# A change to a kernel

A Trainium2 kernel in raw Bass for eight cores. Each change is traced through the code before it is run; then its result is given, and at the end why.

## The inputs

From the reference program:

~~~python
kernel_name = 'mk_adaln_d1_jaxref_2048_691d61'
~~~

The reference program's inputs, by name, type and shape, before any split over the cores:

~~~text
L0_attn_x: float32 [4, 2048, 2048]
L0_attn_Wq: float32 [2048, 2048]
L0_attn_Wk: float32 [2048, 2048]
L0_attn_Wv: float32 [2048, 2048]
L0_attn_Wg: float32 [2048, 48]
L0_attn_Wo: float32 [2048, 2048]
L0_ffn_w_gating: float32 [2, 2048, 8192]
L0_ffn_w_linear: float32 [8192, 2048]
L0_c: float32 [4, 2048]
L0_wmod: float32 [2048, 12288]
~~~

## The kernel

This version passes the check below. Parts that the changes do not touch are left out, as marked.

~~~python
import numpy as np
import ml_dtypes
import concourse.bass as bass
import concourse.mybir as mybir
from concourse.bass_utils import run_bass_kernel_spmd
F32 = mybir.dt.float32
BF16 = mybir.dt.bfloat16
U8 = mybir.dt.uint8
ALU = mybir.AluOpType
AF = mybir.ActivationFunctionType
AX = mybir.AxisListType
BF = ml_dtypes.bfloat16
H, HD, D, NT, OT = 16, 128, 2048, 2048, 1024
NDC = 16
NHC = 64
KAPPA = float(HD) ** -0.5
INVIS = -2097152.0
THR_MIN = -1048576.0
CUR = 4194304.0
KEEP = 2.0 ** 127
EPS = 1e-5
def _cmp_row(b):
    return 32 * (b // 8) + 16 + b % 8
def _blocks(s):
    own = [2 * j + s for j in range(8)]
    oth = [2 * j for j in range(8)] if s == 1 else [15] + [2 * j - 1 for j in range(1, 8)]
    return own, oth
def _perm_ids(s):
    own, oth = _blocks(s)
    return np.concatenate([np.arange(b * 128, b * 128 + 128) for b in own + oth])
def _consts_for_parity(s):
    perm = _perm_ids(s)
# ... lines 33 to 37 left out
    c["cosk"] = np.tile(ck, (2, 1)).astype(BF)
# ... lines 39 to 56 left out
    Z = np.zeros((128, 128), np.float32)
# ... lines 58 to 60 left out
    c["tri"] = (KEEP * (tk <= tq).astype(np.float32)).astype(BF)
    return c
MOD_ORDER = [x for dc in range(16) for x in (16 + dc, dc)] + list(range(32, 96))
def _stage(ins):
    x = np.asarray(ins["L0_attn_x"], dtype=np.float32)
    def f32(n):
        return np.asarray(ins[n], np.float32)
    qkv = np.stack([f32("L0_attn_W" + n).reshape(16, 128, 16, 128) for n in "qkv"])
    wm = f32("L0_wmod").reshape(16, 128, 96, 128)[:, :, MOD_ORDER, :]
# ... lines 70 to 82 left out
    for core in range(8):
# ... lines 84 to 90 left out
        m["cT"] = np.ascontiguousarray(f32("L0_c")[b].reshape(16, 128).T)
        maps.append(m)
    return maps
def _slots():
    out = []
    for g in range(2):
        c0 = 4 * g
        for o in (0, 8):
            out.append((g, [(o + c0, 0, 512, 0)]))
        for o in (0, 8):
            out.append((g, [(o + c0 + 1, 128, 384, 0), (o + c0 + 3, 384, 128, 384)]))
        out.append((g, [(c0 + 2, 256, 256, 0), (8 + c0 + 2, 256, 256, 256)]))
        if g == 1:
            for o in (0, 8):
                for c in range(4):
                    out.append((g, [(o + c, 0, 512, 0)]))
    return out
SLOTS = _slots()
NSL = len(SLOTS)
LAST_OF_G = {max(i for i, s in enumerate(SLOTS) if s[0] == g): g for g in range(2)}
BAND = {5 * g + k: [(jl, a, 8 * a + jl) for jl, a in b]
        for g in range(2) for k, b in enumerate([[(0, 0)], [(0, 1)], [(1, 0), (3, 0)],
                                                 [(1, 1), (3, 1)], [(2, 0), (2, 1)]])}
BSEQ = {p: k for k, p in enumerate(sorted(BAND))}
TRI_SEQ = {p: k for k, p in enumerate(p for p in sorted(BAND) if BAND[p][0][1] == 0)}
PV_AT = {4: [("W", 0), ("W", 1), ("W", 2), ("W", 3)], 5: [("W", 4), ("D", 0), ("D", 1)],
         6: [("D", 2), ("D", 3)], 7: [("D", 4)],
         9: [("W", 5), ("W", 6)], 10: [("W", 7), ("W", 8), ("W", 9)],
         11: [("D", 5), ("D", 6)], 12: [("D", 7), ("D", 8)], 13: [("D", 9), ("D", 10)],
         14: [("D", 11), ("D", 12)], 15: [("D", 13)], 16: [("D", 14)], 17: [("D", 15)],
         18: [("D", 16)], 19: [("D", 17)]}
G_END = {0: 7, 1: 19}
PV_FIRST = {3: [("W", 0), ("W", 1)], 4: [("W", 2), ("W", 3)], 5: [("W", 4)],
            7: [("D", 0), ("D", 1)], 8: [("D", 2), ("D", 3), ("D", 4)],
            10: [("W", 5), ("W", 6)], 11: [("W", 7), ("W", 8), ("W", 9)],
            12: [("D", 5), ("D", 6)], 13: [("D", 7), ("D", 8)], 14: [("D", 9), ("D", 10)],
            15: [("D", 11), ("D", 12)], 16: [("D", 13), ("D", 14)], 17: [("D", 15)],
            18: [("D", 16)], 19: [("D", 17)]}
G_END_FIRST = {0: 8, 1: 19}
MASK_AT = {}
for _p in range(NSL):
    MASK_AT.setdefault((2, 3, 4, 4, 5, 6, 7, 8)[_p] if _p < 8 else _p, []).append(_p)
MASK_FIRST = {5: [0], 6: [1, 2], 7: [3, 4], 8: [5, 6, 7, 8]}
MASK_FIRST.update({p: [p] for p in range(9, NSL)})
NP, NM = 8, 8
N_MM = {"Q": 16, "K": 16, "V": 64}
COST = {"Q": 1.0, "K": 1.0, "V": 0.26}
LATE_V = [("V", H - 1, 1), ("V", H - 1, 3)]
LATE_SLOTS = 5
def _long_tiles(h):
    n = h + 1
    if n == H:
        return LATE_V
    qk = [("Q", n, 0), ("Q", n, 1), ("K", n, 0), ("K", n, 1), ("K", n, 2), ("K", n, 3)]
    if n == H - 1:
        return qk + [("V", n, 0), ("V", n, 2)]
    return qk + [("V", n, 0), ("V", n, 1), ("V", n, 2), ("V", n, 3)]
def _small_at(h):
    n = h + 1
    at = {1 if h < H - 1 else LATE_SLOTS + 1: [("VC", h, 0)], 11: [("OT", h, 0)]}
    if h < 12:
        at[3 if h else 8] = [("MG", h, 0)]
        at[9 if h else 12] = [("MG", h, 1)]
    if h == 0:
        at[3] = [("T", 0, 0), ("T", 0, 1)]
    if h >= 1:
        at[5] = [("OT", h - 1, 1)]
    if n < H:
        at[14] = [("SC", n, 0)]
        at[17] = [("T", n, 0), ("T", n, 1)]
    return at
MG_OF = [("MG", c * 24 // 64 // 2, c * 24 // 64 % 2) for c in range(64)]
MG_BLOCKS = {t: [c for c in range(64) if MG_OF[c] == t] for t in MG_OF}
def _pace(h):
    tiles = _long_tiles(h)
    slow = 2 if h == H - 2 else 1
    costs = [COST[t[0]] * (slow if t[0] == "V" else 1) for t in tiles for _ in range(N_MM[t[0]])]
    ends = [int(x) for x in np.cumsum([N_MM[t[0]] for t in tiles])]
    total = sum(costs)
    nsl = NSL if h < H - 1 else LATE_SLOTS
    counts, done_at, i, acc = [], {}, 0, 0.0
    for p in range(NSL):
        n0 = i
        while i < len(costs) and (acc < total * (p + 1) / nsl - 1e-6 or p >= nsl - 1):
            acc += costs[i]
            i += 1
        counts.append(i - n0)
        done_at[p] = [t for t, en in zip(tiles, ends) if n0 < en <= i]
    return counts, done_at
PACE = [_pace(h) for h in range(H)]
SMALL = [_small_at(h) for h in range(H)]
START_TILES = [("Q", 0, 0), ("Q", 0, 1), ("K", 0, 0), ("K", 0, 1), ("K", 0, 2), ("K", 0, 3),
               ("V", 0, 0), ("V", 0, 1), ("GT", 0, 0), ("V", 0, 2), ("V", 0, 3),
               ("SC", 0, 0)]
PE_ORDER = list(START_TILES)
for _h in range(H):
    for _p in range(NSL):
        PE_ORDER.append(("S", _h, _p))
        PE_ORDER += SMALL[_h].get(_p, [])
        PE_ORDER += PACE[_h][1][_p]
PE_ORDER.append(("OT", H - 1, 1))
F_TILES = [t for t in PE_ORDER if t[0] != "S"]
F_NO = {t: i for i, t in enumerate(F_TILES)}
ACT_KINDS = ("Q", "K", "V", "VC", "OT", "T", "GT", "SC")
DVE_KINDS = ("MG", "SC")
ACT_NO, DVE_NO = {}, {}
for _t in F_TILES:
    if _t[0] in ACT_KINDS:
        ACT_NO[_t] = len(ACT_NO) + 1
    if _t[0] in DVE_KINDS:
        DVE_NO[_t] = len(DVE_NO) + 1
START_BANK = {("K", 0, 0): 0, ("K", 0, 1): 1, ("K", 0, 2): 2, ("K", 0, 3): 3,
              ("Q", 0, 0): 4, ("Q", 0, 1): 5}
F_BANK, F_BEFORE = {}, {}
_kf, _ks, _held = 0, 0, {}
for _t in PE_ORDER:
    if _t in START_BANK:
        F_BANK[_t] = START_BANK[_t]
    elif _t[0] in ("Q", "K", "V"):
        F_BANK[_t] = 6 + _kf % 2
        _kf += 1
    else:
        F_BANK[_t] = 4 + _ks % 2
        _ks += 1
    F_BEFORE[_t] = _held.get(F_BANK[_t])
    _held[F_BANK[_t]] = _t
def _rope_pos(h):
    at = {}
    for p in range(NSL):
        for t in PACE[h][1][p]:
            if t[0] in "QK" and t[2] % 2 == 1:
                at.setdefault(min(p + 2, NSL - 1), []).append(
                    0 if t[0] == "Q" else 1 + t[2] // 2)
    return at
WO_EARLY, WO_FROM = 6, 12
WO_COUNT = [0 if p < WO_FROM else WO_EARLY * 16 * (p - WO_FROM + 1) // (NSL - WO_FROM)
            - WO_EARLY * 16 * (p - WO_FROM) // (NSL - WO_FROM) for p in range(NSL)]
_cum = [sum(WO_COUNT[:p + 1]) for p in range(NSL)]
WO_DONE = {p: [u for u in range(WO_EARLY) if (_cum[p - 1] if p else 0) < 16 * (u + 1) <= _cum[p]]
           for p in range(NSL)}
_ot = F_BANK[("OT", H - 1, 1)]
WO_BANK = [6 + u % 2 if u < 8 else (9 - _ot, _ot, 6, 7)[u % 4] for u in range(32)]
WO_PRIOR = [max([v for v in range(u) if WO_BANK[v] == WO_BANK[u]], default=None) for u in range(32)]
STAT_AT = {}
_v = 0
for _u in range(8, 32):
    STAT_AT[_u] = []
    for _ in range(2):
        if _v <= _u - 2:
            STAT_AT[_u].append(_v)
            _v += 1
STAT_AT[32] = list(range(_v, 32))
UP_ORDER = [(hc, hf) for hf in range(2) for hc in range(4)] + \
           [(hc, hf) for hc in range(4, NHC) for hf in range(2)]
UP_NO = {u: k for k, u in enumerate(UP_ORDER)}
MOD_SLOT = [i % 8 for i in range(32)] + [(0, 1, 8, 9)[i % 4] for i in range(64)]
MOD_AFTER = {3: 0, 6: 1, 9: 2, 12: 3, 15: 4}
MOD_VAL, MOD_PRIOR = [], []
_cnt, _lastin = {}, {}
for _i, _s in enumerate(MOD_SLOT):
    _cnt[_s] = _cnt.get(_s, 0) + 16
    MOD_VAL.append(_cnt[_s])
    MOD_PRIOR.append(_lastin.get(_s))
    _lastin[_s] = _i
def build_nc():
    nc = bass.Bass("TRN2", target_bir_lowering=False)
    def din(name, shape, dt=F32):
        return nc.dram_tensor(name, list(shape), dt, kind="ExternalInput").ap()
    xtok = din("xtok", (NT, D))
    xoT = din("xoT", (128, NDC, OT))
    wqkv = din("wqkv", (H, 128, 3, NDC, 128))
    wo = din("wo", (NDC, 128, NDC, 128))
    wg = din("wg", (128, NDC, 48))
    wu = din("wu", (NHC, 128, 2, NDC, 128))
    wl = din("wl", (NDC, 128, NHC, 128))
    wmod = din("wmod", (96, 128, NDC, 128))
    cT = din("cT", (128, 16))
    cos_c = din("cosk", (128, NT), BF16)
    sin_c = din("sink", (128, NT), BF16)
    ident_c = din("ident", (128, 128), BF16)
    am_c = din("ameans", (128, 256), BF16)
    cmpadd_c = din("cmpadd", (128, 256), BF16)
    curadd_c = din("curadd", (128, 256), BF16)
    swam_c = din("swam", (128, 1024), BF16)
    tri_c = din("tri", (128, 128), BF16)
    outT = nc.dram_tensor("outT", [D, OT], F32, kind="ExternalOutput").ap()
    x2_dr = nc.dram_tensor("x2_dr", [128, NDC, OT], F32, kind="Internal").ap()
# ... lines 278 to 301 left out
    o_done, cmp_rdy, cmb, cmb_k = sem("o_done"), sem("cmp_rdy"), sem("cmb"), sem("cmb_k")
    rope_mul, rope_done, kc_rdy = sem("rope_mul"), sem("rope_done"), sem("kc_rdy")
    pc_rdy, rank_k, tin_rdy = sem("pc_rdy"), sem("rank_k"), sem("tin_rdy")
    wo_ps, x2_rdy, x2b_rdy, sq_rdy, sq_free = (
# ... lines 306 to 312 left out
    AMAX = 210688
    arena = nc.alloc_sbuf_tensor("ARENA", [128, AMAX], U8)
    PS = nc.alloc_psum_tensor("PS", [128, 8, 512], F32)
    def V_(off, shape, dt):
        per = int(np.prod(shape[1:])) * mybir.dt.size(dt)
        assert off % 32 == 0 and off + per <= AMAX, (off, per)
        ap = arena[0:shape[0], off:off + per].bitcast(dt)
        if len(shape) > 2:
            names = [f"d{i}" for i in range(1, len(shape))]
            ap = ap.rearrange("p (" + " ".join(names) + ") -> p " + " ".join(names),
                              **{n: shape[i + 1] for i, n in enumerate(names)})
        return ap
    A, B, C, DD = 0, 65536, 131072, 163840
    hT = V_(A, [128, NDC, NT], BF16)
# ... lines 327 to 363 left out
    PW = V_(SC0 + 10496, [128, 4, 2, 128], BF16)
    SM = SC0 + 12800
# ... lines 366 to 378 left out
    XN_OFF = [B + 12288, B + 16384, B + 20480, B + 57472]
    xn = [V_(o, [128, D], BF16) for o in XN_OFF]
    WM_OFF = [DD + 16384 + 4096 * i for i in range(4)] + [B + 45184, B + 28672, B + 49280, B + 53376]
    WM_OFF += [C + 12288, C + 28672]
    wm_sb = [V_(o, [128, NDC, 128], BF16) for o in WM_OFF]
    WO_OFF = [DD + 16384, DD + 20480, A, A + 4096] + [A + 4096 * dc for dc in range(4, NDC)]
# ... lines 385 to 398 left out
    WL_OFF = [DD + 8192 * i for i in range(4)] + [C + 8192 * i for i in range(4)]
    wl_sb = [V_(o, [128, 32, 128], BF16) for o in WL_OFF]
    x2r = V_(SC0, [128, 2, OT], F32)
    def act_at(hc):
        return act_lo[:, hc, :] if hc < 32 else act_hi[:, hc - 32, :]
    def bank(b):
        return PS[:, b, :]
    OALL = PS[:, 0:4, :]
    NF = len(F_TILES)
    def sync_program(e):
        e.dma_start(out=csb, in_=cT).then_inc(c0_ld, 16)
        e.dma_start(out=ident, in_=ident_c).then_inc(c0_ld, 16)
        def load_x(t):
            if t >= 4:
                e.wait_ge(xn_rdy, t - 3)
            e.dma_start(out=x_sb[:, t % 4, :], in_=xtok[t * 128:(t + 1) * 128, :]
                        ).then_inc(x_ld[t % 4], 16)
# ... lines 416 to 421 left out
        def load_xo(dc):
            e.dma_start(out=x2[:, dc, :], in_=xoT[:, dc, :]).then_inc(xo_ld[dc], 16)
        def swap(p):
            h, i = p // 3, p % 3
            second = ("Q", h, 1) if i == 0 else ("K", h, 2 * i - 1)
            e.wait_ge(f_evA, ACT_NO[second])
            if p >= 2:
                e.wait_ge(rope_done, p - 1)
            e.dma_start(out=swp[0:64, p % 2, :], in_=raw[64:128, p % 2, :]
                        ).then_inc(sw_ld[p % 2], 16)
            e.dma_start(out=swp[64:128, p % 2, :], in_=raw[0:64, p % 2, :]
                        ).then_inc(sw_ld[p % 2], 16)
# ... lines 434 to 439 left out
                swap(3 * h + i)
        e.wait_ge(f_full, F_NO[("V", H - 1, 3)] + 1)
        for dc in range(3, 6):
            load_xo(dc)
        e.wait_ge(s_full, NSL * (H - 1))
        load_xo(6)
        e.wait_ge(s_full, NSL * H)
        load_xo(7)
        load_xo(8)
        e.wait_ge(f_full, NF)
        for dc in range(9, NDC):
            load_xo(dc)
        for u in range(32):
            hf, dc = u // 16, u % 16
            e.wait_ge(x2_rdy, u + 1)
            e.dma_start(out=x2_dr[:, dc, hf * 512:(hf + 1) * 512],
                        in_=x2[:, dc, hf * 512:(hf + 1) * 512]).then_inc(x2_st, 16)
        e.wait_ge(x2_st, 32 * 16)
        e.wait_ge(h2_rdy, 32)
        outv = outT.rearrange("(c p) t -> p c t", p=128)
        def load_x2r(dc):
            if dc >= 2:
                e.wait_ge(out_st[dc % 2], 16 * (dc // 2))
            e.dma_start(out=x2r[:, dc % 2, :], in_=x2_dr[:, dc, :]).then_inc(x2r_ld[dc % 2], 16)
        load_x2r(0)
        load_x2r(1)
        for dc in range(NDC):
            e.wait_ge(res_rdy, 2 * dc + 2)
            e.dma_start(out=outv[:, dc, :], in_=x2r[:, dc % 2, :]).then_inc(out_st[dc % 2], 16)
            if dc + 2 < NDC:
                load_x2r(dc + 2)
        e.wait_ge(out_st[0], 16 * 8)
        e.wait_ge(out_st[1], 16 * 8)
    def gpsimd_program(e):
        def load_mod(c):
            if c >= 36:
                e.wait_ge(f_full, F_NO[MG_OF[c - 36]] + 1)
            elif MOD_PRIOR[c] is not None:
                e.wait_ge(gm_done, MOD_PRIOR[c] + 1)
            e.dma_start(out=wm_sb[MOD_SLOT[c]], in_=wmod[c]).then_inc(wm_ld[MOD_SLOT[c]], 16)
        def load_qkv(h):
            for part in range(3):
                e.dma_start(out=wqkv_sb[:, h % 2, part], in_=wqkv[h, :, part]
                            ).then_inc(w_ld[h % 2][part], 16)
        for c in range(8):
            load_mod(c)
        load_qkv(0)
        e.dma_start(out=wg_sb, in_=wg).then_inc(wg_ld, 16)
        for c in range(8, 32):
            load_mod(c)
        e.wait_ge(xt_full, 64)
        e.wait_ge(rope_done, 2)
        load_qkv(1)
        for h in range(H):
            for c in MG_BLOCKS.get(("MG", h, 0), ()):
                load_mod(32 + c)
            if h + 2 < H:
                e.wait_ge(f_full, F_NO[("V", h, 3)] + 1)
                load_qkv(h + 2)
            for c in MG_BLOCKS.get(("MG", h, 1), ()):
                load_mod(32 + c)
        def load_wo(dc):
            e.dma_start(out=wo_sb[dc], in_=wo[dc]).then_inc(wo_ld[dc], 16)
        e.wait_ge(f_full, F_NO[MG_OF[63]] + 1)
        for dc in range(2):
            load_wo(dc)
        e.wait_ge(f_full, F_NO[("V", H - 1, 3)] + 1)
        for dc in range(2, NDC):
            load_wo(dc)
        def load_up(hc):
            e.dma_start(out=wu_sb[:, hc % 4], in_=wu[hc]).then_inc(wu_ld[hc % 4], 16)
        e.wait_ge(rope_done, 3 * H)
        load_up(0)
        e.wait_ge(f_full, NF)
        load_up(1)
        e.wait_ge(wo_ps, 18)
        load_up(2)
        load_up(3)
        def load_down(u):
            dc, part = u // 2, u % 2
            e.dma_start(out=wl_sb[u % 8], in_=wl[dc, :, part * 32:(part + 1) * 32, :]
                        ).then_inc(wl_ld[u % 8], 16)
        for hc in range(4, NHC):
            e.wait_ge(up_ps, UP_NO[(hc - 4, 1)] + 1)
            load_up(hc)
        for u in range(4):
            e.wait_ge(up_ps, UP_NO[(60 + u, 1)] + 1)
            load_down(u)
        for u in range(4, 32):
            if u >= 8 and u % 2 == 0:
                e.wait_ge(wl_used, (u - 8) // 2 + 1)
            elif u >= 8:
                e.wait_ge(dn_ps, u - 7)
            load_down(u)
    def tensor_program(e):
        def bank_free(t):
            b = F_BEFORE[t]
            if b is not None and b[0] == "S":
                e.wait_ge(p_rdy, b[1] * NSL + b[2] + 1)
            if b in ACT_NO:
                e.wait_ge(f_evA, ACT_NO[b])
            if b in DVE_NO:
                e.wait_ge(f_evV, DVE_NO[b])
        def proj_tile(t):
            kind, n, i = t
            bank_free(t)
            part = 0 if kind == "Q" else 1
            e.wait_ge(w_ld[n % 2][part], 16 * (n // 2 + 1))
            for dc in range(NDC):
                mm = e.matmul(bank(F_BANK[t]), wqkv_sb[:, n % 2, part, dc, :],
                              hT[:, dc, i * 512:(i + 1) * 512],
                              start=(dc == 0), stop=(dc == NDC - 1))
                if dc == NDC - 1:
                    mm.then_inc(f_full, 1)
                yield mm
        def v_tile(t):
# ... lines 556 to 558 left out
            for k in range(4):
                c = 4 * i + k
                for dc in range(NDC):
                    mm = e.matmul(bank(F_BANK[t])[:, k * 128:(k + 1) * 128],
                                  hT[:, dc, c * 128:(c + 1) * 128],
                                  wqkv_sb[:, n % 2, 2, dc, :],
                                  start=(dc == 0), stop=(dc == NDC - 1))
                    if k == 3 and dc == NDC - 1:
                        mm.then_inc(f_full, 1)
                    yield mm
        def vc_tile(t):
            h = t[1]
            bank_free(t)
            e.wait_ge(f_evA, ACT_NO[("V", h, 3)])
            for c in range(16):
                mm = e.matmul(bank(F_BANK[t])[:, 0:128], am[:, 118 - _cmp_row(2 * c):246 - _cmp_row(2 * c)],
                              V_sb[:, h % 2, c, 0:128], start=(c == 0), stop=(c == 15))
                if c == 15:
                    mm.then_inc(f_full, 1)
                yield mm
        def ot_tile(t):
            _, h, g = t
            bank_free(t)
            for jl in range(4):
                e.wait_ge(cmb, 8 * h + 4 * g + jl + 1)
                mm = e.matmul(bank(F_BANK[t])[:, jl * 128:(jl + 1) * 128],
                              o_sb[:, g, jl, :], ident, start=True, stop=True)
                if jl == 3:
                    mm.then_inc(f_full, 1)
                yield mm
        def sc_tile(t):
            n = t[1]
            bank_free(t)
            e.wait_ge(kc_rdy, 2 * n + 2)
            for j in range(8):
                yield e.matmul(bank(F_BANK[t])[:, j * 32:(j + 1) * 32],
                               Q_sb[:, n % 2, j * 128:(j + 1) * 128], kcmp[:, n % 2, :],
                               start=(j == 0), stop=False)
            yield e.matmul(bank(F_BANK[t])[:, 0:256], ident, cmpadd,
                           start=False, stop=True).then_inc(f_full, 1)
        def t_tile(t):
            _, n, i = t
            bank_free(t)
            e.wait_ge(tin_rdy, 3 * n + 3)
            for k in range(4):
                mm = e.matmul(bank(F_BANK[t])[:, k * 128:(k + 1) * 128],
                              Tin[:, 4 * i + k, :], ident, start=True, stop=True)
                if k == 3:
                    mm.then_inc(f_full, 1)
                yield mm
        def mg_tile(t):
            bank_free(t)
            blocks = MG_BLOCKS[t]
            for k, c in enumerate(blocks):
                e.wait_ge(wm_ld[MOD_SLOT[32 + c]], MOD_VAL[32 + c])
                for dc in range(NDC):
                    mm = e.matmul(bank(F_BANK[t])[:, k:k + 1], wm_sb[MOD_SLOT[32 + c]][:, dc, :],
                                  silu[:, dc:dc + 1], start=(dc == 0), stop=(dc == NDC - 1))
                    if k == len(blocks) - 1 and dc == NDC - 1:
                        mm.then_inc(f_full, 1)
                    yield mm
        def wo_tile(u):
# ... lines 621 to 628 left out
            elif u == 8:
                e.wait_ge(p_rdy, NSL * H)
            else:
                e.wait_ge(f_evA, ACT_NO[("OT", H - 1, 1)])
# ... lines 633 to 640 left out
        TILE = {"Q": proj_tile, "K": proj_tile, "V": v_tile, "VC": vc_tile, "OT": ot_tile,
                "SC": sc_tile, "T": t_tile, "MG": mg_tile}
        def xt_tile(t):
            e.wait_ge(xn_rdy, t + 1)
            for i in range(4):
                b = 4 * t + i
                if b >= 6 and b % 2 == 0:
                    e.wait_ge(xt_evA, (b - 6) // 2 + 1)
                elif b >= 6:
# ... lines 650 to 656 left out
        def gemv(dc):
            if dc >= 2:
                e.wait_ge(mod_ev, 2 * (dc - 1))
            for a in range(2):
                c = 2 * dc + a
                e.wait_ge(wm_ld[MOD_SLOT[c]], MOD_VAL[c])
                for kc in range(NDC):
                    mm = e.matmul(bank(6 + dc % 2)[:, a:a + 1], wm_sb[MOD_SLOT[c]][:, kc, :],
                                  silu[:, kc:kc + 1], start=(kc == 0), stop=(kc == NDC - 1))
                mm.then_inc(gm_done, 1)
# ... lines 667 to 690 left out
        for t in START_TILES[6:]:
# ... lines 692 to 700 left out
            elif t[0] == "V":
                for _ in v_tile(t):
                    pass
            elif t[0] == "SC":
                e.wait_ge(c1_ld, 16 * 7)
                for _ in sc_tile(t):
                    pass
        def scores(h, p):
            g, segs = SLOTS[p]
            if p == 0:
                e.wait_ge(rope_done, 3 * h + 3)
            bank_free(("S", h, p))
            sb = bank(F_BANK[("S", h, p)])
            for n, (c, q0, wd, c0) in enumerate(segs):
                qs = slice(g * 512 + q0, g * 512 + q0 + wd)
                mm = e.matmul(sb[:, c0:c0 + wd], K_sb[:, h % 2, c * 128:(c + 1) * 128],
                              Q_sb[:, h % 2, qs], start=(n == 0), stop=(n == len(segs) - 1))
            mm.then_inc(s_full, 1)
        def pv_band(h, p):
            g = SLOTS[p][0]
            grp = 2 * h + g
            e.wait_ge(pw_rdy, 10 * h + BSEQ[p] + 1)
            if p == 0:
                e.wait_ge(f_evA, ACT_NO[("V", h, 3 if h < H - 1 else 2)])
                if h == 0:
                    e.wait_ge(init_rdy, 9)
            elif g == 1 and h == H - 1:
                e.wait_ge(f_evA, ACT_NO[("V", h, 3)])
            for jl, a, c in BAND[p]:
                if a == 0 and grp >= 1:
                    e.wait_ge(cmb, 4 * (grp - 1) + jl + 1)
                mm = e.matmul(bank(jl)[:, 129:258], PW[:, jl, a, :],
                              V_sb[:, h % 2, c + 4 * g, 0:129], start=(a == 0), stop=False)
            mm.then_inc(pw_used, 1)
        def pv(h, p):
            g, segs = SLOTS[p]
            gs = h * NSL + p
            e.wait_ge(pm_rdy, gs + 1)
            P = P_sb[gs % NP]
            for (c, q0, wd, c0) in segs:
                for k in range(wd // 128):
                    jl = q0 // 128 + k
                    mm = e.matmul(bank(jl)[:, 0:129], P[:, c0 + k * 128:c0 + (k + 1) * 128],
                                  V_sb[:, h % 2, c, 0:129], start=False, stop=False)
            mm.then_inc(p_used, 1)
            if p in LAST_OF_G:
                e.wait_ge(f_evA, ACT_NO[("VC", h, 0)])
                for jl in range(4):
                    e.matmul(bank(jl)[:, 258:386],
                             T_sb[:, h % 2, g * 512 + jl * 128:g * 512 + (jl + 1) * 128],
                             vcmp[:, h % 2, :], start=False, stop=True).then_inc(o_done, 1)
        def values(h, p):
            for kind, q in (PV_AT if h else PV_FIRST).get(p, ()):
                if kind == "W":
                    pv_band(h, q)
                else:
                    pv(h, q)
        def fillers(h):
            for t in _long_tiles(h):
                for mm in TILE[t[0]](t):
                    yield mm
            if h == H - 1:
                for u in range(WO_EARLY):
                    for mm in wo_tile(u):
                        yield mm
        for h in range(H):
            stream = fillers(h)
            for p in range(NSL):
                scores(h, p)
                if h >= 1:
                    values(h - 1, NSL + p)
                values(h, p)
                for t in SMALL[h].get(p, ()):
                    for _ in TILE[t[0]](t):
                        pass
                for _ in range(PACE[h][0][p] + (WO_COUNT[p] if h == H - 1 else 0)):
                    next(stream)
            for _ in stream:
                pass
        for p in range(NSL, NSL + 2):
            values(H - 1, p)
        for u in range(WO_EARLY, 8):
            for _ in wo_tile(u):
                pass
        for _ in ot_tile(("OT", H - 1, 1)):
            pass
        def stats(u):
            hf, dc = u // 16, u % 16
            e.wait_ge(x2b_rdy, u + 1)
            e.matmul(bank(hf), ones, x2b[:, u % 2, :], start=(dc == 0), stop=(dc == 15))
            e.wait_ge(sq_rdy, u + 1)
            e.matmul(bank(2 + hf), ones, sqr[:, u % 2, :], start=(dc == 0), stop=(dc == 15)
                     ).then_inc(sq_free, 1)
        for u in range(8, 32):
            for _ in wo_tile(u):
                pass
            for v in STAT_AT[u]:
                stats(v)
        for v in STAT_AT[32]:
            stats(v)
        for k, (hc, hf) in enumerate(UP_ORDER):
            e.wait_ge(wu_ld[hc % 4], 16 * (hc // 4 + 1))
            if k == 0:
                e.wait_ge(x2_rdy, 32)
                e.wait_ge(h2_rdy, 16)
            if k == 2:
                e.wait_ge(var_rdy, 2)
            if k == 4:
                e.wait_ge(h2_rdy, 32)
            if k >= 4:
                e.wait_ge(act_rdy, k - 3)
            for proj in range(2):
                for dc in range(NDC):
                    mm = e.matmul(bank(2 * ((k + 2) % 4) + proj), wu_sb[:, hc % 4, proj, dc, :],
                                  h2[:, hf, dc, :], start=(dc == 0), stop=(dc == NDC - 1))
            mm.then_inc(up_ps, 1)
        for u in range(32):
            dc, part = u // 2, u % 2
            e.wait_ge(wl_ld[u % 8], 16 * (u // 8 + 1))
            if u == 0:
                e.wait_ge(act_rdy, 125)
            if u == 1:
                e.wait_ge(act_rdy, 128)
            for hf in range(2):
                if part == 0 and dc >= 4:
                    e.wait_ge(res_rdy, 2 * (dc - 4) + hf + 1)
                for hl in range(32):
                    mm = e.matmul(bank((2 * dc + hf + 4) % 8), wl_sb[u % 8][:, hl, :],
                                  act_at(part * 32 + hl)[:, hf * 512:(hf + 1) * 512],
                                  start=(part == 0 and hl == 0), stop=(part == 1 and hl == 31))
                if part == 1:
                    mm.then_inc(dn_ps, 1)
                elif hf == 1:
                    mm.then_inc(wl_used, 1)
    def scalar_program(e):
        e.wait_ge(c0_ld, 32)
        e.activation(silu1, csb, AF.Exp, scale=-1.0).then_inc(silu_e, 1)
        def xt_out(t):
            for i in (0, 2):
                b = 4 * t + i
                e.wait_ge(xt_full, b + 1)
                e.activation(hT[:, 4 * i:4 * i + 4, t * 128:(t + 1) * 128],
                             bank(b % 6).rearrange("p (c n) -> p c n", c=4), AF.Copy
                             ).then_inc(xt_evA, 1)
# ... lines 845 to 855 left out
                         scale=rstd1[:, t:t + 1]).then_inc(xn_rdy, 1)
            if t >= 1:
                xt_out(t - 1)
        xt_out(15)
        def drain(t):
            kind, n, i = t
            src = bank(F_BANK[t])
            e.wait_ge(f_full, F_NO[t] + 1)
            if kind == "VC":
                e.activation(vcmp[:, n % 2, :], src[:, 0:128], AF.Copy).then_inc(f_evA, 1)
            elif kind == "V":
                e.activation(V_sb[:, n % 2, 4 * i:4 * i + 4, 0:128],
                             src.rearrange("p (c d) -> p c d", c=4), AF.Copy).then_inc(f_evA, 1)
            elif kind in "QK":
                p = 3 * n + (0 if kind == "Q" else 1 + i // 2)
                if p >= 2:
                    e.wait_ge(rope_done, p - 1)
                e.activation(raw[:, p % 2, (i % 2) * 512:(i % 2 + 1) * 512], src, AF.Copy
                             ).then_inc(f_evA, 1)
            elif kind == "OT":
                e.activation(oT[:, i, n, :], src, AF.Copy).then_inc(f_evA, 1)
            elif kind == "SC":
                if n >= 1:
                    e.wait_ge(tin_rdy, 3 * n)
                e.activation(pc.rearrange("p a b -> p (a b)"), src[:, 0:256], AF.Exp,
                             scale=KAPPA / 64.0).then_inc(f_evA, 1)
            elif kind == "T":
                e.activation(T_sb[:, n % 2, i * 512:(i + 1) * 512], src, AF.Identity, scale=tsc
                             ).then_inc(f_evA, 1)
            elif kind == "GT":
                e.activation(gates.rearrange("p a b -> p (a b)"), src[:, 0:384], AF.Exp,
                             scale=-1.0).then_inc(f_evA, 1)
        def cmp_out(h, g):
            grp = 2 * h + g
            e.wait_ge(o_done, 4 * grp + 4)
            if grp >= 1:
                e.wait_ge(cmb, 4 * grp)
            e.activation(t_sb, OALL[:, :, 258:386], AF.Copy).then_inc(cmp_rdy, 1)
        for t in START_TILES:
            if t[0] in ACT_KINDS:
                drain(t)
        for h in range(H):
            for p in range(NSL):
                gs = h * NSL + p
                e.wait_ge(s_full, gs + 1)
                if gs >= NP:
                    e.wait_ge(p_used, gs - NP + 1)
                e.activation(P_sb[gs % NP], bank(F_BANK[("S", h, p)]), AF.Exp, scale=KAPPA
                             ).then_inc(p_rdy, 1)
                if p == G_END[1] - NSL and h >= 1:
                    cmp_out(h - 1, 1)
                if p == (G_END if h else G_END_FIRST)[0]:
                    cmp_out(h, 0)
                for t in SMALL[h].get(p, []) + PACE[h][1][p]:
                    if t[0] in ACT_KINDS:
                        drain(t)
        cmp_out(H - 1, 1)
        drain(("OT", H - 1, 1))
        def apply2(k):
            hf, dc = k // 16, k % 16
            e.wait_ge(t2_rdy, k + 1)
            e.activation(h2[:, hf, dc, :], t2[:, k % 2, :], AF.Identity,
                         bias=modv[:, 48 + dc:49 + dc], scale=onepc[:, 16 + dc:17 + dc]
                         ).then_inc(h2_rdy, 1)
        def rstd2(hf):
            e.wait_ge(var_rdy, hf + 1)
            e.activation(varr, varr, AF.Ln, bias=epsv).then_inc(ln2_a, 1)
            e.wait_ge(ln2_a, hf + 1)
            e.activation(rstdr, varr, AF.Exp, scale=-0.5).then_inc(rstd_rdy, 1)
        e.wait_ge(mod2_rdy, 3)
        e.wait_ge(cmb, 8 * H)
        for u in range(32):
            hf, dc = u // 16, u % 16
            e.wait_ge(x2_rdy, u + 1)
            if u >= 2:
                e.wait_ge(sq_free, u - 1)
            e.activation(x2b[:, u % 2, :], x2[:, dc, hf * 512:(hf + 1) * 512], AF.Copy
                         ).then_inc(x2b_rdy, 1)
            e.activation(sqr[:, u % 2, :], x2[:, dc, hf * 512:(hf + 1) * 512], AF.Square
                         ).then_inc(sq_rdy, 1)
            if u == 18:
                rstd2(0)
            if 19 <= u < 27:
                apply2(2 * (u - 19))
                apply2(2 * (u - 19) + 1)
        rstd2(1)
        for k in range(16, 32):
            apply2(k)
        for k in range(128):
            e.wait_ge(up_ps, k + 1)
            if k >= 2:
                e.wait_ge(act_rdy, k - 1)
            e.activation(gel[:, k % 2, :], bank(2 * ((k + 2) % 4)), AF.Gelu_apprx_tanh
                         ).then_inc(gel_rdy, 1)
    def vector_program(e):
        e.memset(epsv, EPS).then_inc(init_rdy, 1)
        e.memset(ones, 1.0).then_inc(init_rdy, 1)
        e.memset(V_sb[:, :, :, 128:130], 1.0).then_inc(init_rdy, 1)
        e.memset(Tin, 0.0).then_inc(init_rdy, 1)
        e.memset(tsc, 1.0).then_inc(init_rdy, 1)
        e.wait_ge(init_rdy, 5)
        for q in range(4):
            e.memset(tsc[32 * q:32 * q + 16], KEEP).then_inc(init_rdy, 1)
        lnk = 0
        e.wait_ge(silu_e, 1)
        e.tensor_scalar(silu1, silu1, 1.0, None, ALU.add).then_inc(dve_ln, 1)
        e.wait_ge(dve_ln, 1)
# ... lines 963 to 966 left out
        def stats1(t):
            nonlocal lnk
            e.wait_ge(x_ld[t % 4], 16 * (t // 4 + 1))
            for q in range(4):
                e.bn_stats(out=bnst[:, t % 4, q, :], in_=x_sb[:, t % 4, q * 512:(q + 1) * 512]
                           ).then_inc(dve_ln, 1)
                lnk += 1
            e.wait_ge(dve_ln, lnk)
            e.bn_aggr(out=mv[:, t, :], in_=bnst[:, t % 4]).then_inc(st_rdy, 1)
        def xt_out(t):
            for i in (1, 3):
                b = 4 * t + i
                e.wait_ge(xt_full, b + 1)
                e.tensor_copy(hT[:, 4 * i:4 * i + 4, t * 128:(t + 1) * 128],
                              bank(b % 6).rearrange("p (c n) -> p c n", c=4)
                              ).then_inc(xt_evV, 1)
        def mod_evac(dc):
            e.wait_ge(gm_done, 2 * dc + 2)
            e.tensor_scalar(onepc[:, dc:dc + 1], bank(6 + dc % 2)[:, 0:1], 1.0, None, ALU.add
                            ).then_inc(mod_ev, 1)
            e.tensor_copy(modv[:, dc:dc + 1], bank(6 + dc % 2)[:, 1:2]).then_inc(mod_ev, 1)
# ... lines 988 to 1008 left out
        def rope(n, i):
# ... lines 1010 to 1018 left out
            e.wait_ge(rope_mul, 2 * p + 2)
            e.tensor_tensor(dst, raw[:, b, :], swp[:, b, :], ALU.add).then_inc(rope_done, 1)
            if i >= 1:
                e.wait_ge(rope_done, p + 1)
                with nc.allow_low_precision("block sums are rounded as the means are"):
                    e.reduce_sum(kcmp[:, n % 2, 16 * (i - 1):16 * i],
# ... lines 1025 to 1061 left out
        def drain(t):
            kind, n, i = t
            e.wait_ge(f_full, F_NO[t] + 1)
            if kind == "MG":
                blocks = MG_BLOCKS[t]
                e.tensor_copy(modv[:, 32 + blocks[0]:33 + blocks[-1]],
                              bank(F_BANK[t])[:, 0:len(blocks)]).then_inc(f_evV, 1)
            elif kind == "SC":
                top8(t)
        ck = 0
        def combine(h, g):
            nonlocal ck
            e.wait_ge(cmp_rdy, 2 * h + g + 1)
            e.reciprocal(rden, OALL[:, :, 128:258:129]).then_inc(cmb_k, 1)
            e.wait_ge(cmb_k, ck + 1)
            e.tensor_tensor(cof, rden, gates[:, 4 * g:4 * g + 4, 16 + h:33 + h:16], ALU.mult
                            ).then_inc(cmb_k, 1)
            e.wait_ge(cmb_k, ck + 2)
            if h >= 1:
                e.wait_ge(f_full, F_NO[("OT", h - 1, g)] + 1)
            for jl in range(4):
                e.scalar_tensor_tensor(t_sb[:, jl, :], bank(jl)[:, 0:128], cof[:, jl, 0:1],
                                       t_sb[:, jl, :], ALU.mult, ALU.add).then_inc(cmb_k, 1)
            for jl in range(4):
                e.wait_ge(cmb_k, ck + 3 + jl)
                e.scalar_tensor_tensor(o_sb[:, g, jl, :], bank(jl)[:, 129:257], cof[:, jl, 1:2],
                                       t_sb[:, jl, :], ALU.mult, ALU.add).then_inc(cmb, 1)
            ck += 6
# ... lines 1090 to 1114 left out
        def heads(P, p):
            k = p % 5
            if k < 2:
                return P[:, 0:128]
            return P.rearrange("p (s n) -> p s n", n=128)[:, 0:(3 if k == 4 else 4):(2 if k == 4 else 3), :]
        def twice(tab):
            return tab.unsqueeze(1).broadcast_to([128, 2, 128])
        def band(h, p):
            k, gs = p % 5, h * NSL + p
            P = P_sb[gs % NP]
            e.wait_ge(p_rdy, gs + 1)
# ... lines 1126 to 1129 left out
            if k == 0:
                e.tensor_tensor(PW[:, 0, 0, :], heads(P, p), own, ALU.min).then_inc(pw_rdy, 1)
                e.tensor_tensor(heads(P, p), heads(P, p), tri, ALU.min).then_inc(tri_k, 1)
            elif k == 1:
                e.tensor_tensor(PW[:, 0, 1, :], heads(P, p), swam[:, 0, 128:256] if p == 1 else oth,
                                ALU.min).then_inc(pw_rdy, 1)
            elif k == 2:
                e.tensor_tensor(PW[:, 1:4:2, 0, :], heads(P, p), twice(own), ALU.min
                                ).then_inc(pw_rdy, 1)
                e.tensor_tensor(heads(P, p), heads(P, p), twice(tri), ALU.min).then_inc(tri_k, 1)
            elif k == 3:
                e.tensor_tensor(PW[:, 1:4:2, 1, :], heads(P, p), twice(oth), ALU.min
                                ).then_inc(pw_rdy, 1)
            else:
                e.tensor_tensor(PW[:, 2, :, :], heads(P, p),
                                swam[:, 1, 0:256].rearrange("p (s n) -> p s n", s=2), ALU.min
                                ).then_inc(pw_rdy, 1)
                e.wait_ge(pw_rdy, nb + 1)
                e.tensor_tensor(P[:, 0:128], P[:, 0:128], tri, ALU.min).then_inc(tri_k, 1)
        m_count = 0
        m_of = {}
        def spread(h, p):
            nonlocal m_count
            g, segs = SLOTS[p]
            gs = h * NSL + p
            e.wait_ge(f_evA, ACT_NO[("T", h, g)])
            if gs >= NM:
                e.wait_ge(pm_rdy, gs - NM + 1)
            for (c, q0, wd, c0) in segs:
                q = g * 512 + q0
                e.stream_shuffle(M_32[:, gs % NM, c0 // 2:(c0 + wd) // 2],
                                 T_32[:, h % 2, q // 2:(q + wd) // 2], [c] * 32
                                 ).then_inc(m_rdy, 1)
                m_count += 1
            m_of[gs] = m_count
        def select(h, p):
            gs = h * NSL + p
            P = P_sb[gs % NP]
            e.wait_ge(m_rdy, m_of[gs])
            if p in TRI_SEQ:
                e.wait_ge(tri_k, 6 * h + TRI_SEQ[p] + 1)
            elif p in BAND:
                e.wait_ge(pw_rdy, 10 * h + BSEQ[p] + 1)
            else:
                e.wait_ge(p_rdy, gs + 1)
            e.tensor_tensor(P, P, M_sb[:, gs % NM, :], ALU.min).then_inc(pm_rdy, 1)
        def residual(u):
            hf, dc = u // 16, u % 16
            if hf == 0:
                e.wait_ge(xo_ld[dc], 16)
            e.wait_ge(wo_ps, u + 1)
            x2u = x2[:, dc, hf * 512:(hf + 1) * 512]
            e.scalar_tensor_tensor(x2u, bank(WO_BANK[u]), modv[:, 32 + dc:33 + dc], x2u,
                                   ALU.mult, ALU.add).then_inc(x2_rdy, 1)
        for h in range(H):
            ropes = _rope_pos(h)
            if h == H - 1:
                e.wait_ge(f_evV, DVE_NO[MG_OF[63]])
                clamp(32)
                clamp(80)
                e.tensor_scalar(onepc[:, 16:32], modv[:, 64:80], 1.0, None, ALU.add
                                ).then_inc(mod2_rdy, 1)
                e.wait_ge(mod2_rdy, 3)
            for p in range(NSL):
                gs = h * NSL + p
                if p in BAND:
                    band(h, p)
                at = MASK_AT if h else MASK_FIRST
                for q in at.get(p, ()):
                    select(h, q)
                for q in at.get(p + 1, ()):
                    spread(h, q)
                if p == G_END[1] - NSL and h >= 1:
                    combine(h - 1, 1)
                if p == (G_END if h else G_END_FIRST)[0]:
                    combine(h, 0)
                for t in SMALL[h].get(p, []) + PACE[h][1][p]:
                    if t[0] in DVE_KINDS:
                        drain(t)
                for i in ropes.get(p, ()):
                    rope(h + 1, i)
                if h == H - 1:
                    for u in WO_DONE[p]:
                        residual(u)
        combine(H - 1, 1)
        vk = 0
        def norm2(hf):
            nonlocal vk
            e.wait_ge(sq_free, 16 * hf + 16)
            if hf == 1:
                e.wait_ge(t2_rdy, 16)
            e.tensor_scalar(mrr, bank(hf), 1.0 / D, None, ALU.mult).then_inc(var_k, 1)
            e.wait_ge(var_k, vk + 1)
            e.tensor_tensor(rstdr, mrr, mrr, ALU.mult).then_inc(var_k, 1)
            e.wait_ge(var_k, vk + 2)
            vk += 2
            e.scalar_tensor_tensor(varr, bank(2 + hf), 1.0 / D, rstdr, ALU.mult, ALU.subtract
                                   ).then_inc(var_rdy, 1)
        def norm2b(hf):
            e.wait_ge(rstd_rdy, hf + 1)
            e.tensor_tensor(mrr, mrr, rstdr, ALU.mult).then_inc(mr_rdy, 1)
            e.wait_ge(mr_rdy, hf + 1)
        def apply2(k):
            hf, dc = k // 16, k % 16
            if k >= 2:
                e.wait_ge(h2_rdy, k - 1)
            e.tensor_tensor(t2[:, k % 2, :], x2[:, dc, hf * 512:(hf + 1) * 512], rstdr, ALU.mult
                            ).then_inc(t1_k, 1)
            e.wait_ge(t1_k, k + 1)
            e.tensor_tensor(t2[:, k % 2, :], t2[:, k % 2, :], mrr, ALU.subtract
                            ).then_inc(t2_rdy, 1)
        for u in range(WO_EARLY, 32):
            residual(u)
            if u == 17:
                e.wait_ge(x2_rdy, 16)
                norm2(0)
            if u == 18:
                norm2b(0)
            if 19 <= u < 27:
                apply2(2 * (u - 19))
                apply2(2 * (u - 19) + 1)
        e.wait_ge(x2_rdy, 32)
        norm2(1)
        norm2b(1)
        for k in range(16, 32):
            apply2(k)
        for k, (hc, hf) in enumerate(UP_ORDER):
            if hc == 32 and hf == 0:
                e.wait_ge(x2_st, 32 * 16)
            e.wait_ge(gel_rdy, k + 1)
# ... lines 1260 to 1269 left out
    with nc.Block() as blk:
        @blk.sync
        def _(eng):
            sync_program(eng)
        @blk.gpsimd
        def _(eng):
            gpsimd_program(eng)
        @blk.tensor
        def _(eng):
            tensor_program(eng)
        @blk.vector
        def _(eng):
            vector_program(eng)
        @blk.scalar
        def _(eng):
            scalar_program(eng)
    return nc
def kernel(**inputs):
    maps = _stage(inputs)
    nc = build_nc()
    res = run_bass_kernel_spmd(nc, maps, core_ids=list(range(8)))
    out = np.zeros((4, NT, D), np.float32)
    for core in range(8):
        b, s = core // 2, core % 2
        own = _perm_ids(s)[0:OT]
        oTv = np.asarray(res.results[core]["outT"])
        out[b, own] = oTv.T
    return out
~~~

## The check

Each version is built for the chip and then run in the instruction-level simulator with its race detector on. The run must end, and the outputs must be finite and agree with the reference within bounds. A version can fail by a data race, a semaphore race, a deadlock, NaN or inf, wrong values, a read of memory that it has not written, or a refusal by the build. The simulator fills memory that was never written with NaN and refuses most reads of bytes that still belong to an earlier tile. The race detector takes semaphore waits and drains, with what follows from them, as order. Queue order serves between TensorE's matmuls and transposes, except in the row-tile case below; on another engine it does not order a compute instruction's write after an earlier compute instruction's read, whatever the distance. It also counts as data races, when nothing orders them, two engines on one PSUM bank and 32-partition quadrant, reads included; two matmuls from different row tiles of one tiling mode into one bank and quadrant; and two Pool instructions in which different Q7 cores both read or both write the same 16 partitions, the cores being counted from each operand's start partition. A wait on an engine's compute instruction covers its earlier compute instructions. Most reads of SBUF or PSUM bytes last written under another tensor's name are refused, padding included.

## Change 1, to the kernel above

~~~diff
--- before.py
+++ after.py
@@ -149,7 +149,7 @@
     n = h + 1
     at = {1 if h < H - 1 else LATE_SLOTS + 1: [("VC", h, 0)], 11: [("OT", h, 0)]}
     if h < 12:
-        at[3 if h else 8] = [("MG", h, 0)]
+        at[6 if h else 8] = [("MG", h, 0)]
         at[9 if h else 12] = [("MG", h, 1)]
     if h == 0:
         at[3] = [("T", 0, 0), ("T", 0, 1)]
@@ -179,6 +179,10 @@
     return counts, done_at
 PACE = [_pace(h) for h in range(H)]
 SMALL = [_small_at(h) for h in range(H)]
+def _tiles_at(h, p):
+    small = SMALL[h].get(p, [])
+    return ([t for t in small if t[0] == "T"] + PACE[h][1][p] +
+            [t for t in small if t[0] != "T"])
 START_TILES = [("Q", 0, 0), ("Q", 0, 1), ("K", 0, 0), ("K", 0, 1), ("K", 0, 2), ("K", 0, 3),
                ("V", 0, 0), ("V", 0, 1), ("GT", 0, 0), ("V", 0, 2), ("V", 0, 3),
                ("SC", 0, 0)]
@@ -186,8 +190,7 @@
 for _h in range(H):
     for _p in range(NSL):
         PE_ORDER.append(("S", _h, _p))
-        PE_ORDER += SMALL[_h].get(_p, [])
-        PE_ORDER += PACE[_h][1][_p]
+        PE_ORDER += _tiles_at(_h, _p)
 PE_ORDER.append(("OT", H - 1, 1))
 F_TILES = [t for t in PE_ORDER if t[0] != "S"]
 F_NO = {t: i for i, t in enumerate(F_TILES)}
@@ -215,13 +218,7 @@
     F_BEFORE[_t] = _held.get(F_BANK[_t])
     _held[F_BANK[_t]] = _t
 def _rope_pos(h):
-    at = {}
-    for p in range(NSL):
-        for t in PACE[h][1][p]:
-            if t[0] in "QK" and t[2] % 2 == 1:
-                at.setdefault(min(p + 2, NSL - 1), []).append(
-                    0 if t[0] == "Q" else 1 + t[2] // 2)
-    return at
+    return {7: [0], 10: [1], 13: [2]}
 WO_EARLY, WO_FROM = 6, 12
 WO_COUNT = [0 if p < WO_FROM else WO_EARLY * 16 * (p - WO_FROM + 1) // (NSL - WO_FROM)
             - WO_EARLY * 16 * (p - WO_FROM) // (NSL - WO_FROM) for p in range(NSL)]
@@ -490,13 +487,14 @@
         e.wait_ge(xt_full, 64)
         e.wait_ge(rope_done, 2)
         load_qkv(1)
+        for c in MG_BLOCKS[("MG", 0, 0)] + MG_BLOCKS[("MG", 0, 1)]:
+            load_mod(32 + c)
         for h in range(H):
-            for c in MG_BLOCKS.get(("MG", h, 0), ()):
-                load_mod(32 + c)
             if h + 2 < H:
                 e.wait_ge(f_full, F_NO[("V", h, 3)] + 1)
+                e.wait_ge(rope_done, 3 * h + 6)
                 load_qkv(h + 2)
-            for c in MG_BLOCKS.get(("MG", h, 1), ()):
+            for c in MG_BLOCKS.get(("MG", h + 1, 0), []) + MG_BLOCKS.get(("MG", h + 1, 1), []):
                 load_mod(32 + c)
         def load_wo(dc):
             e.dma_start(out=wo_sb[dc], in_=wo[dc]).then_inc(wo_ld[dc], 16)
@@ -770,11 +768,17 @@
                 if h >= 1:
                     values(h - 1, NSL + p)
                 values(h, p)
-                for t in SMALL[h].get(p, ()):
-                    for _ in TILE[t[0]](t):
-                        pass
+                small = SMALL[h].get(p, ())
+                for t in small:
+                    if t[0] == "T":
+                        for _ in t_tile(t):
+                            pass
                 for _ in range(PACE[h][0][p] + (WO_COUNT[p] if h == H - 1 else 0)):
                     next(stream)
+                for t in small:
+                    if t[0] != "T":
+                        for _ in TILE[t[0]](t):
+                            pass
             for _ in stream:
                 pass
         for p in range(NSL, NSL + 2):
@@ -906,7 +910,7 @@
                     cmp_out(h - 1, 1)
                 if p == (G_END if h else G_END_FIRST)[0]:
                     cmp_out(h, 0)
-                for t in SMALL[h].get(p, []) + PACE[h][1][p]:
+                for t in _tiles_at(h, p):
                     if t[0] in ACT_KINDS:
                         drain(t)
         cmp_out(H - 1, 1)
@@ -1203,7 +1207,7 @@
                     combine(h - 1, 1)
                 if p == (G_END if h else G_END_FIRST)[0]:
                     combine(h, 0)
-                for t in SMALL[h].get(p, []) + PACE[h][1][p]:
+                for t in _tiles_at(h, p):
                     if t[0] in DVE_KINDS:
                         drain(t)
                 for i in ropes.get(p, ()):
~~~

### Trace

1. The diff, hunk by hunk.
   - `_small_at`: MG(h,0) moves from slot 3 to slot 6 for h >= 1.
   - New `_tiles_at`: T tiles first, then the paced Q/K/V tiles, then other small tiles.
   - `PE_ORDER`: uses that order, so `F_NO`, `ACT_NO`, `DVE_NO`, `F_BANK`, `F_BEFORE` are renumbered.
   - `_rope_pos`: returns the fixed `{7: [0], 10: [1], 13: [2]}`.
   - `gpsimd_program`: MG(0,*) loads are hoisted, `rope_done >= 3h+6` is added before `load_qkv(h + 2)`, and MG loads run one head ahead into `wm_sb` slots 0, 1, 8, 9.
   - `tensor_program`: T, then the paced stream, then other small tiles.
   - `scalar_program` and `vector_program`: drains in `_tiles_at` order.

2. Does the issue order on TensorE equal `F_TILES`? Per slot the code issues the score, T tiles, `PACE[h][0][p]` stream matmuls, then the other small tiles. `_tiles_at` lists T, tiles ending in that slot, others. Since `f_full` rises on a tile's last matmul, the two agree. Banks 6 and 7 belong to Q/K/V by alternation (after the start tiles), and banks 4 and 5 to scores and small tiles; no paced tile of the loop uses 4 or 5. `F_BEFORE` is computed from the same list, so each `bank_free` names the actual prior holder.

3. Do drains match `ACT_NO` and `DVE_NO`? Both engines filter `_tiles_at(h, p)` by kind, and the numbers come from `F_TILES` in the same order. At slot 14 ACT drains V(n,1) and then SC(n); the list has V then SC. The match holds.

4. Pace by hand. `SLOTS` has 5 + 5 + 8 entries, so NSL = 18. For h <= 13 the total cost is 96 + 256 * 0.26 = 162.56, or 9.03 per slot. Ending slots: Q0 at 1, Q1 at 3, K0 at 5, K1 at 6 (the loop reaches 64 against 63.2), K2 at 8, K3 at 10, V0 at 12, V1 at 14, V2 at 16, V3 at 17. For h = 14 two V tiles at double cost total 66.56 as well, so the Q/K slots are the same. Old rope slots were 5, 8, 12; new ones are 7, 10, 13.

5. Can a later rope stall the drains? The K2 drain has p = 3n+2 and waits `rope_done >= 3n+1`, which is rope 0 at VectorE slot 7. ACT reaches that drain at slot 8. Before slot 7's rope, VectorE does `band`, `select(6)`, `spread(7)`, `spread(8)` and `combine(h, 0)`; the last waits `cmp_rdy`, given by ACT at slot 7 before its drains, from `o_done` of TensorE slot 7. None needs slot 8. In head 0 slot 7 needs `p_rdy` up to slot 7 only, and the combine is at 8. Rope 1 at slot 10 needs K1, drained at slot 6. Rope 2 at slot 13 needs K3, drained at slot 10. SC at slot 14 waits `kc_rdy >= 2n+2` from that rope. No cycle for heads 0 to 14.

6. Can the Pool loads block themselves? Block c of MG uses slot (0,1,8,9)[c % 4], and from c = 4 waits the tile of c-4. MG(0,*) is c = 0..5: c = 4 waits MG(0,0), at head 0 slot 8, whose blocks 0..2 are already issued. Iteration 0 then waits `rope_done >= 6`, head 0 slot 13, loads qkv(2), and loads c = 6..10; c = 10 waits MG(1,0), head 1 slot 6, after its own c = 6, 7 are issued. Head 1 slot 0 needs qkv(2), issued earlier. A middle trip, h = 5, waits 21, met at head 5 slot 13. The last `load_qkv` trip, h = 13, waits 45, met in head 13. No cycle.

7. Is c = 3 (`C + 28672`) loaded too early now? It formerly followed the `f_full` wait of V(0,3); now it follows `xt_full >= 64` and `rope_done >= 2` only. The layout of that area at the start is in left-out lines, so an overlap cannot be read off; c = 2 at `C + 12288` had only those waits already. This remains open and carries little weight.

8. The final head. `_rope_pos` formerly scanned `PACE[h][1]` for odd Q/K tiles. For h = 15 `_long_tiles` returns `LATE_V`, only V tiles, so the old function returned an empty dict there. The new one returns three slots for every h. Does the consumer guard it? The printed lines in `vector_program` are `ropes = _rope_pos(h)` and `for i in ropes.get(p, ()): rope(h + 1, i)`, with no test on h. At h = 15, slot 7, VectorE therefore executes `rope(16, 0)`, a head that does not exist (H = 16, heads 0..15).

9. What does rope 48 need? The rope adds `raw[:, b, :]` to `swp[:, b, :]`; its p is 3 * 16 + 0 = 48. `swp` is written by `swap(p)` on the sync queue, which signals `sw_ld[p % 2]`, 32 per swap. For p = 48, `swap` would look up `ACT_NO[("Q", 16, 1)]`; `F_TILES` holds no Q tile of head 16, since `_long_tiles(14)` ends at n = 15. So no swap 48 can have been built, and `sw_ld[0]` ends at 24 swaps * 32 = 768 (p = 0, 2, ..., 46).

10. Does `rope` wait on `sw_ld`? Its opening lines are left out. The rope must consume the DMA's bytes, and no printed line waits on `sw_ld`; the Trainium skill's page on DMA says that data is known to have landed only at the full semaphore increment, so the passing kernel, checked for races, needs that wait on VectorE. For p = 48 the count following the pattern is 32 * 25 = 800, above 768 for ever. A guard inside `rope`, or a table lookup there that raises, cannot be excluded, but nothing printed suggests either.

11. Consequence. VectorE stops at head 15 slot 7. `select(15, 7)` and later never run, so `pm_rdy` stops; TensorE's `pv` waits on `pm_rdy`, ACT waits `p_used`, and sync waits `x2_rdy`. The run cannot end. If the wait were absent, the extra rope would reread old `raw` and overwrite the even-parity Q of a finished head, a different outcome.

12. Weighing. Reordering, banks, drain counts and Pool loads close for heads 0 to 14. The open early load of step 7 is only possible. The unguarded rope for head 16 is met on every schedule. The expected result is a hang in the last head, with VectorE waiting for a swap that no queue issues.

Verdict before the run: it deadlocks (chance of passing: 4 in 100).

### Result

The version deadlocked.

~~~text
DeadlockException: Deadlock detected!
simulate(): machine quiescent with 5 timeline(s) still parked — deadlock:
  Core 0: DVE is stuck at I-23953 (EventSemaphore, just before kernel.py:1019): sw_ld0 (Sem123) is 768 and must be >= 800. Everything found on this core that adds to it has run; SP I-272 (DMACopy, kernel.py:429) is the last in program order.
  Core 0: PE is stuck at I-12685 (EventSemaphore, just before kernel.py:730): pw_rdy (Sem197) is 158 and must be >= 159. DVE I-23960 (TensorTensor, kernel.py:1145) would add 1, but comes 7 instructions after I-23953, where DVE is stuck; 1 more instruction would add to it.
  Core 0: SP is stuck at I-283 (EventSemaphore, just before kernel.py:420): s_full (Sem194) is 281 and must be >= 288. PE I-12695 (Matmult, kernel.py:714) would add 1, but comes 10 instructions after I-12685, where PE is stuck; 6 more instructions would add to it.
  Core 0: ACT is stuck at I-26344 (EventSemaphore, just before kernel.py:907): s_full (Sem194) is 281 and must be >= 282. PE I-12695 (Matmult, kernel.py:714) would add 1, but comes 10 instructions after I-12685, where PE is stuck; 6 more instructions would add to it.
  Core 0: PL is stuck at I-707 (EventSemaphore, just before kernel.py:508): f_full (Sem191) is 279 and must be >= 281. PE I-12714 (Matmult, kernel.py:582) would add 1, but comes 29 instructions after I-12685, where PE is stuck; 1 more instruction would add to it.
~~~

## Trying a fix

Steps 8 to 10 found this fault: DVE is stuck with `sw_ld0` at 768 against 800, the wait of the rope numbered 48. `return {7: [0], 10: [1], 13: [2]}` must become empty for the last head; mending the table keeps the new slots elsewhere and leaves the loop unchanged.

~~~diff
--- before.py
+++ after.py
@@ -219,5 +219,5 @@
     _held[F_BANK[_t]] = _t
 def _rope_pos(h):
-    return {7: [0], 10: [1], 13: [2]}
+    return {7: [0], 10: [1], 13: [2]} if h + 1 < H else {}
 WO_EARLY, WO_FROM = 6, 12
 WO_COUNT = [0 if p < WO_FROM else WO_EARLY * 16 * (p - WO_FROM + 1) // (NSL - WO_FROM)
~~~

Heads 0 to 14 schedule three ropes each, which with head 0's own three makes 48, exactly what `e.wait_ge(rope_done, 3 * H)` asks for. The last head schedules none, so `band` and `select` go on. The remaining risk is a fault in the tail that the hang hid, or a race from the earlier load of block 3 at `C + 28672`. The run came through fifteen heads without naming one, so passing is likely. Chance of passing: 90 in 100.

The patched version passed the check.

The patched version passed, so the run confirms that the last head's rope entries were the fault and shows no second one behind the hang; it was not run on a chip. The patch cures the fault: three ropes for each of heads 0 to 14, with head 0's own three, make the 48 counts of `rope_done`. It adds no order and gives up no part of the change, and no other printed place needs mending.

## Why change 1 failed

The deciding rule comes from the code: a wait for more than the sum of all increments never ends. Before the change, the old `_rope_pos` scanned `PACE[h][1]`; for head 15 that holds only the V tiles of `LATE_V`, so it returned nothing and the loop called no rope. A chip would hang too, since no queue issues that swap.

The trace in hindsight. The forecast of a hang was right. Steps 8 to 10 decided it, and the counts of steps 9 and 10 are exact. Step 10 inferred a wait in the left-out lines of `rope` from the need to order the read after the DMA, and the message confirms it.

Step 11 is false on the blocked waits. "TensorE's `pv` waits on `pm_rdy`": it stops in `pv_band`, on `pw_rdy`. "ACT waits `p_used`": it waits on `s_full`. "sync waits `x2_rdy`": it too waits on `s_full`, before its load of `xoT` block 7.

Step 7's early load of block 3 stays in the patched version, whose pass shows no race there in the simulator. The same pass bears out the no-cycle findings of steps 5 and 6 in the simulator.

To carry over. When a schedule computed from the tile lists is replaced by a fixed table, check the iterations for which the old computation came out empty, and count each consumer's wait there against all increments the producing queue issues.
